# A change to a kernel

A Trainium2 kernel in raw Bass. Each change is traced through the code before it is run; then its result is given, and at the end why.

## The kernel

This version passes the check below. Parts that the changes do not touch are left out, as marked.

~~~python
from contextlib import ExitStack
import numpy as np
import concourse.bass as bass
from concourse import mybir
from concourse.alu_op_type import AluOpType as ALU
ACT = mybir.ActivationFunctionType
AX_X = mybir.AxisListType.X
F32 = mybir.dt.float32
F16 = mybir.dt.float16
I32 = mybir.dt.int32
P = 128
L = 512
T = L // P
D = 128
H = 16
HD = D // H
R = 32
HG = P // R
G = H // HG
# ... lines 20 to 22 left out
NV = HD + 1
# ... lines 24 to 26 left out
E = 4
NE = E + 1
# ... lines 29 to 38 left out
NQKV1 = 3 * D + E
STEPS = [(g, i) for g in range(G) for i in range(T)]
NS = len(STEPS)
SLOTS = NS * HG
BLOCKS_TO = [sum(i + 1 for _, i in STEPS[:n]) for n in range(NS + 1)]
NBLK = BLOCKS_TO[NS]
RING_AT = [0, 512, 1536, 3072]
NPB = 4
# ... lines 47 to 70 stand in the diff
    def at(self, b, k):
        return b * self.per + k
class Schedule:
    def __init__(self, nb):
        self.nb = nb
# ... lines 76 to 92 stand in the diff
                        key = ("qkv", layer, b, p - p0)
                        self.g_ps[key], self.g_taken[key] = ps, taken
                        ps, taken = ps + 1, taken + 1
                if 0 <= p - GATE0 < T:
                    self.g_ps["gate", 0, b, p - GATE0] = ps
                    self.g_ps["up", 0, b, p - GATE0] = ps + 1
                    self.g_taken["gate", 0, b, p - GATE0] = taken
                    self.g_taken["up", 0, b, p - GATE0] = taken + 1
                    ps, taken = ps + 2, taken + 2
                if p in GATE1:
                    self.g_ps["gate", 1, b, GATE1.index(p)] = ps
                    self.g_taken["gate", 1, b, GATE1.index(p)] = taken
                    ps, taken = ps + 1, taken + 1
                if p - 1 in GATE1:
                    self.g_ps["up", 1, b, GATE1.index(p - 1)] = ps
                    self.g_taken["up", 1, b, GATE1.index(p - 1)] = taken
                    ps, taken = ps + 1, taken + 1
    def has(self, b):
# ... lines 111 to 126 stand in the diff
    plan = Schedule(NB)
    has = plan.has
    with ExitStack() as ctx:
        def sb(name, shape, dt=F32):
            return ctx.enter_context(nc.sbuf_tensor(name, shape, dt))
        def signal(name, per=1):
            return Signal(ctx.enter_context(nc.semaphore(name)), per)
# ... lines 134 to 143 left out
        sel_t = sb("sel_t", [P, HG * NV])
# ... lines 145 to 153 left out
        wo_pad_t = sb("wo_pad_t", [P, G, D])
        wgq = sb("wgq", [P, 384])
        wuq = sb("wuq", [P, 384])
        wdq = sb("wdq", [P, 3, D])
        wqkv1_t = sb("wqkv1_t", [P, NQKV1])
        wout1_t = sb("wout1_t", [P, D])
        eg_t = sb("eg_t", [P, NE, I1])
        eu_t = sb("eu_t", [P, NE, I1])
        ed_t = sb("ed_t", [P, NE, 3, D])
# ... lines 163 to 168 left out
        xq = sb("xq", [P, T * D])
        xn1 = xq[:, :].rearrange("p (t d) -> p t d", t=T)
        o_t = xn1
# ... lines 172 to 184 left out
        qkT0 = sb("qkT0", [P, G, 2, L], F16)
# ... lines 186 to 189 left out
        hid = sb("hid", [P, T * I0])
        hqT = sb("hqT", [P, T, 3, P])
        ring = sb("ring", [P, 5120])
        neg_max = sb("neg_max", [P, 2, HG])
        row_sum = sb("row_sum", [P, 2, HG])
        row_rcp = sb("row_rcp", [P, 2, HG])
        pb = sb("pb", [P, NPB, HG * P])
        o_stack = sb("o_stack", [P, G, L])
        lin = sb("lin", [P, NLIN, T, P])
# ... lines 199 to 215 left out
        def bank(k):
            return ps[:, k, :]
# ... lines 218 to 223 left out
        PV, G0, G1, Y = 4, 5, 6, 7
# ... lines 225 to 307 left out
        def block_index(b, m, k):
            return NBLK * b + BLOCKS_TO[m] + k
        def on_scalar(c):
            return c % 2 == 0
        def blocks(ap):
            return ap.rearrange("p (n k) -> p n k", k=FP4)
        block = ctx.enter_context(nc.Block())
        @block.sync
        def _(sp):
# ... lines 317 to 320 left out
            def store(b):
                sp.wait_ge(y_taken.sem, y_taken.at(b, 1 + NE))
# ... lines 323 to 342 left out
        def _(dve):
            def fp4_steps(src, buf, n, done, b):
                amax, step, rcp = (buf[:, k, 0:n] for k in (0, 1, 0))
                dve.tensor_reduce(amax, blocks(src), AX_X, ALU.max, apply_absolute_value=True).then_inc(done.sem, 1)
                dve.wait_ge(done.sem, done.at(b, 1))
                dve.tensor_scalar(step, amax, 1.0 / 6.0, 1e-12, ALU.mult, ALU.max).then_inc(done.sem, 1)
                dve.wait_ge(done.sem, done.at(b, 2))
                dve.reciprocal(rcp, step).then_inc(done.sem, 1)
            def fp4_magic(m, a, done, b):
                dve.tensor_scalar(m.bitcast(I32), a.bitcast(I32), 0x7F800000, None, ALU.bitwise_and).then_inc(done.sem, 1)
                dve.wait_ge(done.sem, done.at(b, 1))
                dve.tensor_scalar(m, m, 1.0, HALF_STEP, ALU.max, ALU.mult).then_inc(done.sem, 1)
# ... lines 355 to 363 left out
            W = hid[:, 0:BW * FP4]
# ... lines 365 to 384 left out
            def rope(b, layer, t):
# ... lines 386 to 388 left out
                elif layer and has(b + 2):
                    dve.wait_ge(qk_ok[0].sem, qk_ok[0].at(b + 2, t + 3))
                src = bank(G0 + t % 2)[:, 0:2 * D].rearrange("p (h x) -> p h x", x=HD)
# ... lines 392 to 400 left out
                if layer:
                    dve.tensor_copy(gl[:, t, :], bank(G0 + t % 2)[:, 3 * D:NQKV1]).then_inc(glog_ok.sem, 1)
            def biased(b, s):
                n, r = divmod(s, HG)
                g, i = STEPS[n]
                w, h = i + 1, HG * g + r
                q = plan.score["score", b, s]
                dve.wait_ge(s_ps.sem, q + 1)
                if r == 0 and NS * b + n >= T:
                    bb, m = divmod(NS * b + n - T, NS)
                    dve.wait_ge(t_ps.sem, plan.turn["probs", bb, m, i] + 1)
                src, dst = bank(score_bank(q))[:, 0:w * P], ring_of(i, r)
                if w <= 2:
                    add = bias_t[:, 1 + h, 256 - w * P:256]
                else:
                    half = w * P // 2
                    src = src.rearrange("p (a n) -> p a n", a=2)
                    dst = dst.rearrange("p (a n) -> p a n", a=2)
                    add = bias_t[:, 0:h + 2:h + 1, 256 - half:256]
                dve.tensor_tensor_reduce(out=dst, in0=src, in1=add, scale=-1.0, scalar=NO_MIN, op0=ALU.add, op1=ALU.min,
                                         accum_out=neg_max[:, n % 2, r:r + 1]).then_inc(s_taken.sem, 1)
            def row_rcp_of(b, m):
                dve.wait_ge(exp_ok.sem, exp_ok.at(b, HG * (m + 1)))
                if NS * b + m >= 2:
                    dve.wait_ge(p_ok.sem, HG * (NS * b + m - 1))
                dve.reciprocal(row_rcp[:, m % 2, :], row_sum[:, m % 2, :]).then_inc(rcp_ok.sem, 1)
            def store_probs(b, m, k):
                c, q = block_index(b, m, k), plan.turn["probs", b, m, k]
                dve.wait_ge(t_ps.sem, q + 1)
                if c >= NPB:
                    dve.wait_ge(pv_ps.sem, c - NPB + 1)
                dve.tensor_scalar(pb[:, c % NPB, :], bank(turn_bank(q)), 0.0, None, ALU.max).then_inc(t_taken[q % 2].sem, 1)
            def store_stack0(b, g):
# ... lines 434 to 441 stand in the diff
                if name == "fx":
                    dve.tensor_copy(x_future[:, b % 2, :], src[:, 0:T - 1]).then_inc(s_taken.sem, 1)
                elif name == "fv":
                    dve.tensor_tensor(v_future[:, :, :], src[:, 0:T - 1].unsqueeze(2).broadcast_to([P, T - 1, H]),
                                      head_of_t[:, :].unsqueeze(1).broadcast_to([P, T - 1, H]), ALU.mult).then_inc(s_taken.sem, 1)
                elif name == "fy":
                    dve.tensor_copy(y_future[0:H, :, :], src[0:H, 0:(T - 1) * D].rearrange("p (i d) -> p i d", d=D)).then_inc(s_taken.sem, 1)
                elif name == "kv":
                    mask = head_mask_t[:, :, :].rearrange("p h c -> p (h c)")
                    dve.tensor_tensor(state_d[:, :] if k else state[:, 0, :], src[:, 0:H * NV], mask, ALU.mult).then_inc(s_taken.sem, 1)
                    dve.wait_ge(s_taken.sem, q + 1)
                    if k:
                        dve.tensor_tensor(state[:, k, :], state[:, k - 1, :], state_d[:, :], ALU.add).then_inc(st_ok.sem, 1)
                elif name == "lin":
                    if k >= NLIN:
                        dve.wait_ge(t_ps.sem, plan.turn["intra", b, (k - NLIN) // HG] + 1)
                    dve.tensor_tensor(lin[:, k % NLIN, :, :], src.rearrange("p (t n) -> p t n", n=P),
                                      tri_t[:, :].unsqueeze(1).broadcast_to([P, T, P]), ALU.mult).then_inc(s_taken.sem, 1)
                else:
                    tot = src[:, 0:H * NV].rearrange("p (h c) -> p h c", c=NV)
                    dve.tensor_scalar(den[:, 0, :], tot[:, :, HD], 1e-6, None, ALU.max).then_inc(den_ok.sem, 1)
                    dve.wait_ge(den_ok.sem, den_ok.at(b, k + 1))
                    dve.reciprocal(den[:, 1, :], den[:, 0, :]).then_inc(dr_ok.sem, 1)
                    dve.wait_ge(dr_ok.sem, dr_ok.at(b, k + 1))
                    dve.tensor_tensor(o_t[:, k, :].rearrange("p (h x) -> p h x", x=HD), tot[:, :, 0:HD],
                                      den[:, 1, :].unsqueeze(2).broadcast_to([P, H, HD]), ALU.mult).then_inc(s_taken.sem, 1)
            def silu0(b, t):
                dve.wait_ge(tanh0_ok.sem, tanh0_ok.at(b, t + 1))
                if has(b - 1):
                    dve.wait_ge(t_ps.sem, plan.turn["hid", b - 1, t] + 1)
                dve.scalar_tensor_tensor(out=hid[:, t * I0:(t + 1) * I0], in0=tanh0[:, t % 2, :], scalar=1.0,
                                         in1=bank(G0)[:, 0:I0], op0=ALU.add, op1=ALU.mult).then_inc(g_taken.sem, 1)
            def hidden0(b, t):
                v = hid[:, t * I0:(t + 1) * I0]
                dve.wait_ge(g_ps.sem, plan.g_ps["up", 0, b, t] + 1)
                dve.wait_ge(g_taken.sem, plan.g_taken["up", 0, b, t])
                dve.scalar_tensor_tensor(out=v, in0=v, scalar=0.5, in1=bank(G1)[:, 0:I0],
                                         op0=ALU.mult, op1=ALU.mult).then_inc(g_taken.sem, 1)
            def silu1(b, u):
                e, c = divmod(u, 3)
# ... lines 482 to 485 left out
                dve.scalar_tensor_tensor(out=h1[0:n, e % 2, c, :], in0=tanh1[0:n, u % 2, :], scalar=1.0,
                                         in1=bank(G0)[0:n, :], op0=ALU.add, op1=ALU.mult).then_inc(g_taken.sem, 1)
            def hidden1(b, u):
                e, c = divmod(u, 3)
# ... lines 490 to 493 left out
                dve.scalar_tensor_tensor(out=v, in0=v, scalar=0.5, in1=bank(G1)[0:n, :],
# ... lines 495 to 542 left out
            def accumulate(b, e):
                dve.wait_ge(y_ps.sem, y_ps.at(b, e + 2))
                y = bank(Y).rearrange("p (t d) -> p t d", t=T)
# ... lines 546 to 558 left out
            def beside(b, p):
# ... lines 560 to 567 left out
                if p == 6:
                    dve.wait_ge(x_scaled.sem, x_scaled.at(b, 1))
                    fp4_magic(x_m[:, :], xq[:, :], x_magic, b)
                if 0 <= p - QKV0 - 1 < T:
                    rope(b, 0, p - QKV0 - 1)
                if 0 <= p - GATE0 - 1 < T:
                    silu0(b, p - GATE0 - 1)
                    hidden0(b, p - GATE0 - 1)
                if p == GATE0 + 8:
                    dve.wait_ge(g_taken.sem, plan.g_taken["up", 0, b, T - 1] + 1)
                    fp4_steps(hid[:, :], q_step, BH, h_step_ok, b)
                if p == GATE0 + 14:
                    dve.wait_ge(h_scaled.sem, h_scaled.at(b, T))
                    fp4_magic(q_m[:, :], hid[:, :], h_magic, b)
                if p == ADD_X1:
                    dve.wait_ge(y_ps.sem, y_ps.at(b, 1))
                    dve.wait_ge(x1_in.sem, x1_in.at(b, 16))
                    dve.tensor_tensor(x1[:, :, :], x1[:, :, :], bank(Y).rearrange("p (t d) -> p t d", t=T),
                                      ALU.add).then_inc(y_taken.sem, 1)
                if p == ADD_X1 + 1:
                    dve.wait_ge(y_taken.sem, y_taken.at(b, 1))
                    norm_stats(b, 1, x1)
                if p == ADD_X1 + 3:
                    if has(b + 2):
                        dve.wait_ge(t_ps.sem, plan.turn["xq", b + 2, 0] + 1)
                    norm(b, 1, x1, xn1)
                if 0 <= p - QKV1 - 1 < T:
                    rope(b, 1, p - QKV1 - 1)
                if 0 <= p - QKV1 - 4 < T:
                    elu_high(b, p - QKV1 - 4)
                if 0 <= p - QKV1 - 2 < T:
                    elu_low(b, p - QKV1 - 2)
                if p == QKV1 + 7:
                    router_a(b)
                if p == QKV1 + 10:
                    router_b(b)
                if p == QKV1 + 12:
                    router_c(b)
                if p - 1 in GATE1:
                    silu1(b, GATE1.index(p - 1))
                if p - 2 in GATE1:
                    hidden1(b, GATE1.index(p - 2))
                for e in range(NE):
                    if p == DOWN1[e] + 5:
                        accumulate(b, e)
# ... lines 613 to 631 stand in the diff
        @block.gpsimd
        def _(pool):
            for k in range(2):
                pool.memset(qx[k][:, :, :, :], 0.0)
                pool.memset(kx[k][:, :, :, :], 0.0)
            pool.memset(vx0[:, :, :, :], 0.0)
            pool.memset(vx1[:, :, :], 0.0).then_inc(s_setp.sem, 1)
            pool.wait_ge(s_setp.sem, 1)
# ... lines 640 to 644 left out
            def times_block(dst, src, v, n, done):
                pool.tensor_tensor(blocks(dst), blocks(src), by_block(v, n), ALU.mult).then_inc(done.sem, 1)
            W, WM = hid[:, 0:BW * FP4], q_m[:, 0:BW * FP4]
# ... lines 648 to 669 left out
            def scale_probs(b, m, r):
                g, i = STEPS[m]
                pool.wait_ge(rcp_ok.sem, rcp_ok.at(b, m + 1))
                e = ring_of(i, r)
                pool.tensor_scalar(e, e, row_rcp[:, m % 2, r:r + 1], tau_row[:, i, HG * g + r:HG * g + r + 1],
# ... lines 675 to 677 left out
            def beside(b, p):
                if p == 1:
                    rstd_of(b, 0)
                if p == 4:
                    pool.wait_ge(x_step_ok.sem, x_step_ok.at(b, 3))
                    if has(b - 3):
                        pool.wait_ge(t_ps.sem, plan.turn["o1", b - 3, 0] + 1)
                    times_block(xq[:, :], xn[:, :, :].rearrange("p t d -> p (t d)"), x_step[:, 0, :], BX, x_scaled)
                if p == 7:
                    pool.wait_ge(x_magic.sem, x_magic.at(b, 2))
                    pool.tensor_tensor(xq[:, :], xq[:, :], x_m[:, :], ALU.add).then_inc(x_fp4.sem, 1)
                if p == 8:
                    pool.wait_ge(x_fp4.sem, x_fp4.at(b, 1))
                    pool.tensor_tensor(xq[:, :], xq[:, :], x_m[:, :], ALU.subtract).then_inc(x_fp4.sem, 1)
                if p == 9:
                    pool.wait_ge(x_fp4.sem, x_fp4.at(b, 2))
                    times_block(xq[:, :], xq[:, :], x_step[:, 1, :], BX, x_fp4)
                if 0 <= p - QKV0 - 2 < T:
                    rope_add(b, 0, p - QKV0 - 2)
                if 0 <= p - QKV0 - 4 < T:
                    stack_low(b, 0, p - QKV0 - 4)
                if 0 <= p - GATE0 - 9 < T:
                    t = p - GATE0 - 9
                    pool.wait_ge(h_step_ok.sem, h_step_ok.at(b, 3))
                    times_block(part(hid, t), part(hid, t), q_step[:, 0, t * NT:(t + 1) * NT], NT, h_scaled)
                if 0 <= p - GATE0 - 15 < T:
                    t = p - GATE0 - 15
                    pool.wait_ge(h_magic.sem, h_magic.at(b, 2))
                    pool.tensor_tensor(part(hid, t), part(hid, t), part(q_m, t), ALU.add).then_inc(h_added.sem, 1)
                if 0 <= p - GATE0 - 19 < T:
                    t = p - GATE0 - 19
                    pool.wait_ge(h_added.sem, h_added.at(b, t + 1))
                    pool.tensor_tensor(part(hid, t), part(hid, t), part(q_m, t), ALU.subtract).then_inc(h_rounded.sem, 1)
# ... lines 711 to 720 left out
            for f, s in plan.slots():
                for b, p in plan.beside(f, s):
                    beside(b, p)
                before = NS * f + s // HG - 1
# ... lines 725 to 727 left out
        def _(act):
            def turned(key, dst, width=L):
                q = plan.turn[key]
                act.wait_ge(t_ps.sem, q + 1)
                act.copy(dst, bank(turn_bank(q))[:, 0:width]).then_inc(t_taken[q % 2].sem, 1)
            def store_v(b, layer, t):
# ... lines 734 to 741 left out
                act.copy(dst[:, 0:H * NV].rearrange("p (h c) -> p h c", c=NV)[:, :, 0:HD],
                         bank(G0 + t % 2)[:, 2 * D:3 * D].rearrange("p (h x) -> p h x", x=HD)).then_inc(g_taken.sem, 1)
            def stack_high(b, layer, t):
                if layer:
                    act.wait_ge(elu_ok.sem, elu_ok.at(b, t + 1))
                else:
                    act.wait_ge(qk_ok[0].sem, qk_ok[0].at(b, t + 1))
                    if t == 0 and has(b - 1):
                        act.wait_ge(t_ps.sem, plan.turn["stack0", b - 1, G - 1] + 1)
# ... lines 751 to 754 left out
            def store_stack1(b, g):
                q = plan.turn["stack1", b, g]
                act.wait_ge(t_ps.sem, q + 1)
                act.copy(qkT1[:, g % 2, :, :], bank16(turn_bank(q)).rearrange("p (a n) -> p a n", a=2)).then_inc(t_taken[q % 2].sem, 1)
            def exp_with_sum(b, s):
                n, r = divmod(s, HG)
                act.wait_ge(s_taken.sem, plan.score["score", b, s] + 1)
                if r == 0 and NS * b + n >= 2:
                    act.wait_ge(rcp_ok.sem, NS * b + n - 1)
                e = ring_of(STEPS[n][1], r)
                act.activation(e, e, ACT.Exp, bias=neg_max[:, n % 2, r:r + 1], scale=-1.0,
                               accum_out=row_sum[:, n % 2, r:r + 1]).then_inc(exp_ok.sem, 1)
            def store_probs(b, m, k):
                c, q = block_index(b, m, k), plan.turn["probs", b, m, k]
                act.wait_ge(t_ps.sem, q + 1)
                if c >= NPB:
                    act.wait_ge(pv_ps.sem, c - NPB + 1)
                act.activation(pb[:, c % NPB, :], bank(turn_bank(q)), ACT.Relu).then_inc(t_taken[q % 2].sem, 1)
            def store_o(b, g):
                act.wait_ge(pv_ps.sem, pv_ps.at(b, BLOCKS_TO[T * (g + 1)]))
                if g == 0 and b:
                    act.wait_ge(y_ps.sem, y_ps.at(b - 1, 1))
                act.copy(o_stack[:, g, :], bank(PV)).then_inc(os_ok.sem, 1)
            def tanh_gate0(b, t):
# ... lines 779 to 781 left out
                elif has(b - 3):
                    act.wait_ge(g_taken.sem, plan.g_taken["gate", 1, b - 3, 3 * NE - 1] + 1)
                act.activation(tanh0[:, t % 2, :], bank(G0)[:, 0:I0], ACT.Tanh, scale=0.5).then_inc(tanh0_ok.sem, 1)
            def tanh_gate1(b, u):
# ... lines 786 to 789 left out
                elif has(b + 2):
                    act.wait_ge(g_taken.sem, plan.g_taken["gate", 0, b + 2, T - 1] + 1)
                elif b:
                    act.wait_ge(g_taken.sem, plan.g_taken["gate", 1, b - 1, 3 * NE - 1] + 1)
                act.activation(tanh1[0:n, u % 2, :], bank(G0)[0:n, :], ACT.Tanh, scale=0.5).then_inc(tanh1_ok.sem, 1)
# ... lines 795 to 797 left out
            def beside(b, p):
                if p == TURN_X:
                    turned(("x", b, 0), xnT[:, :])
                if p == TURN_XQ:
                    turned(("xq", b, 0), xqT[:, :])
                if 0 <= p - QKV0 - 1 < T:
                    store_v(b, 0, p - QKV0 - 1)
                if 0 <= p - QKV0 - 3 < T:
# ... lines 806 to 813 stand in the diff
                if 0 <= p - QKV1 - 1 < T:
                    store_v(b, 1, p - QKV1 - 1)
                if 0 <= p - QKV1 - 3 < T:
                    elu_exp(b, p - QKV1 - 3)
                if 0 <= p - QKV1 - 5 < T:
                    stack_high(b, 1, p - QKV1 - 5)
                if p == QKV1 + 8:
                    act.wait_ge(r_ok.sem, r_ok.at(b, 2))
                    act.activation(gs[:, 0, :, :], gl[:, :, :], ACT.Exp).then_inc(rexp_ok.sem, 1)
                if p in GATE1:
                    tanh_gate1(b, GATE1.index(p))
                if p in STACK1:
                    store_stack1(b, STACK1.index(p))
                if p == TURN_Q32:
                    turned(("q32", b, 0), qT32[:, :])
                if p in INTRA:
                    g = INTRA.index(p)
                    turned(("intra", b, g), nd[:, g, :])
                if p == TURN_O1:
                    turned(("o1", b, 0), oT[:, :])
            for k in range(3):
                act.wait_ge(s_wT.sem, k + 1)
                if k < 2:
                    act.copy((wgq, wuq)[k][:, :], bank(k)[:, 0:384]).then_inc(s_wTs.sem, 1)
                else:
                    act.copy(wdq[:, 0:2, :], bank(2)[:, 0:2 * D].rearrange("p (c d) -> p c d", c=2)).then_inc(s_wTs.sem, 1)
# ... lines 840 to 853 stand in the diff
        def _(pe):
            idf, id16 = identf[:, :], ident16[:, :]
            pe.wait_ge(s_first.sem, N_FIRST)
            pe.wait_ge(s_wqp.sem, 4)
            for k in range(2):
                for c in range(3):
                    last = pe.transpose(bank(k)[:, c * P:(c + 1) * P], hid[:, (3 * k + c) * D:(3 * k + c + 1) * D], idf)
                last.then_inc(s_wT.sem, 1)
            for c, (r0, n) in enumerate(CH0):
                last = pe.transpose(bank(2)[0:n, c * P:(c + 1) * P], hid[:, 6 * D + r0:6 * D + r0 + n], idf)
            last.then_inc(s_wT.sem, 1)
# ... lines 865 to 868 left out
            def score_ticket(key):
                q = plan.score[key]
                if q >= 2:
                    pe.wait_ge(s_taken.sem, q - 1)
                return bank(score_bank(q))
# ... lines 874 to 881 left out
            def turn(key, src):
                o = bank(turn_bank(turn_ticket(key)))
                for t in range(T):
                    last = pe.transpose(o[:, t * P:(t + 1) * P], src(t), idf)
                last.then_inc(t_ps.sem, 1)
            def qkv(b, layer, t):
                w = wqkv1_t if layer else wqkv0_t
                before = plan.g_taken["qkv", layer, b, 0] if t < 2 else plan.g_taken["qkv", layer, b, t] - 1
                if before:
                    pe.wait_ge(g_taken.sem, before)
                if t == 0:
                    wait_turned(("xn1" if layer else "x", b, 0))
                pe.matmul(bank(G0 + t % 2)[:, 0:w.shape[1]], (xn1T if layer else xnT)[:, t * P:(t + 1) * P], w[:, :],
                          start=True, stop=True).then_inc(g_ps.sem, 1)
            def stack(b, layer, g):
                pe.wait_ge(lo_ok[layer].sem, lo_ok[layer].at(b, 2 * T))
                o = bank16(turn_bank(turn_ticket((f"stack{layer}", b, g))))
                for a, v in enumerate((qx[layer], kx[layer])):
                    for t in range(T):
                        last = pe.transpose(o[:, (a * T + t) * P:(a * T + t + 1) * P],
                                            v[:, t, HG * g:HG * (g + 1), :].rearrange("p h r -> p (h r)"), id16)
                last.then_inc(t_ps.sem, 1)
            def scores(b, s):
                n, r = divmod(s, HG)
                g, i = STEPS[n]
                rows = slice(R * r, R * (r + 1))
                if i == 0 and r == 0:
                    wait_turned(("stack0", b, g))
                o = score_ticket(("score", b, s))
                pe.matmul(o[:, 0:(i + 1) * P], qkT0[rows, g, 0, i * P:(i + 1) * P], qkT0[rows, g, 1, 0:(i + 1) * P],
                          start=True, stop=True).then_inc(s_ps.sem, 1)
            def turn_probs(b, m, k):
                i = STEPS[m][1]
                if k == 0:
                    pe.wait_ge(p_ok.sem, p_ok.at(b, HG * (m + 1)))
                o = bank(turn_bank(turn_ticket(("probs", b, m, k))))
                for r in range(HG):
                    last = pe.transpose(o[:, r * P:(r + 1) * P], ring_of(i, r)[:, k * P:(k + 1) * P], idf)
                last.then_inc(t_ps.sem, 1)
            def pv(b, m, k):
                g, i = STEPS[m]
                c = block_index(b, m, k)
                wait_turned(("probs", b, m, k))
                if m == 0 and k == 0:
                    pe.wait_ge(g_taken.sem, plan.g_taken["qkv", 0, b, T - 1] + 1)
                if i == 0 and k == 0 and G * b + g:
                    pe.wait_ge(os_ok.sem, os_ok.at(b, g))
                for r in range(HG):
                    v0 = NV * (HG * g + r)
# ... lines 931 to 938 stand in the diff
                    for j in range(1, T):
                        last = pe.matmul(o[:, 0:T - 1], xn[:, j, :], suffix_t[:, j, :], start=(j == 1), stop=(j == T - 1))
                elif name == "fv":
                    o = score_ticket((name, b, k))
                    pe.wait_ge(s_taken.sem, plan.score["fx", b, 0] + 1)
                    last = pe.matmul(o[:, 0:T - 1], wqkv0_t[:, 2 * D:3 * D], x_future[:, b % 2, :], start=True, stop=True)
                elif name == "fy":
                    o = score_ticket((name, b, k))
                    pe.wait_ge(s_taken.sem, plan.score["fv", b, 0] + 1)
                    for i in range(T - 1):
                        last = pe.matmul(o[0:H, i * D:(i + 1) * D], v_future[:, i, :], wo_t[:, :], start=True, stop=True)
                elif name == "kv":
                    pe.wait_ge(elu_ok.sem, elu_ok.at(b, k + 1))
                    pe.wait_ge(g_taken.sem, plan.g_taken["qkv", 1, b, k] + 1)
                    o = score_ticket((name, b, k))
                    last = pe.matmul(o[:, 0:H * NV], qk[:, k, D:2 * D], vx1[:, k, 0:H * NV], start=True, stop=True)
                elif name == "lin":
                    g, r = divmod(k, HG)
                    rows = slice(R * r, R * (r + 1))
                    if r == 0:
                        wait_turned(("stack1", b, g))
                    o = score_ticket((name, b, k))
                    for t in range(T):
                        ts = slice(t * P, (t + 1) * P)
                        last = pe.matmul(o[:, ts], qkT1[rows, g % 2, 1, ts], qkT1[rows, g % 2, 0, ts], start=True, stop=True)
                else:
                    if k == 0:
                        for g in range(G):
                            wait_turned(("intra", b, g))
                        wait_turned(("q32", b, 0))
                        pe.wait_ge(st_ok.sem, st_ok.at(b, T - 2))
                    o = score_ticket((name, b, k))
                    ts = slice(k * P, (k + 1) * P)
                    if k:
                        pe.matmul(o[:, 0:H * NV], qT32[:, ts], state[:, k - 1, :], start=True, stop=False)
                    for g in range(G):
                        last = pe.matmul(o[:, g * HG * NV:(g + 1) * HG * NV], nd[:, g, ts], sel_t[:, :], start=(k == 0), stop=(g == G - 1 or k == 0))
                last.then_inc(s_ps.sem, 1)
            def gate_up0(b, t):
                if t == 0:
                    wait_turned(("xq", b, 0))
                pe.wait_ge(g_taken.sem, plan.g_taken["gate", 0, b, t])
                pe.matmul(bank(G0)[:, 0:I0], xqT[:, t * P:(t + 1) * P], wgq[:, 0:I0], start=True, stop=True).then_inc(g_ps.sem, 1)
                pe.matmul(bank(G1)[:, 0:I0], xqT[:, t * P:(t + 1) * P], wuq[:, 0:I0], start=True, stop=True).then_inc(g_ps.sem, 1)
            def expert_gate(b, u):
                e, c = divmod(u, 3)
                r0, n = CH1[c]
                pe.wait_ge(g_taken.sem, plan.g_taken["gate", 1, b, u] - (u > 0))
                pe.matmul(bank(G0)[0:n, :], eg_t[:, e, r0:r0 + n], xn1T[:, :], start=True, stop=True).then_inc(g_ps.sem, 1)
            def expert_up(b, u):
                e, c = divmod(u, 3)
# ... lines 990 to 992 left out
                pe.matmul(bank(G1)[0:n, :], eu_t[:, e, r0:r0 + n], xn1T[:, :], start=True, stop=True).then_inc(g_ps.sem, 1)
            def turn_hidden(b, t):
                if t == 0:
                    pe.wait_ge(h_fp4.sem, h_fp4.at(b, T))
                o = bank(turn_bank(turn_ticket(("hid", b, t))))
                for c, (r0, n) in enumerate(CH0):
                    last = pe.transpose(o[0:n, c * P:(c + 1) * P], hid[:, t * I0 + r0:t * I0 + r0 + n], idf)
                last.then_inc(t_ps.sem, 1)
            def down0(b, t):
                if t == 0 and b:
# ... lines 1003 to 1009 stand in the diff
                    pe.wait_ge(s_taken.sem, plan.score["fy", b, 0] + 1)
                ts = slice(t * P, (t + 1) * P)
                o = bank(Y)[:, t * D:(t + 1) * D]
# ... lines 1013 to 1019 stand in the diff
                pe.wait_ge(s_taken.sem, plan.score["lin", b, HG * g + HG - 1] + 1)
                o = bank(turn_bank(turn_ticket(("intra", b, g))))
                for t in range(T):
                    for r in range(HG):
                        v = HG * g + r
                        last = pe.matmul(o[R * r:R * (r + 1), t * P:(t + 1) * P], vx1[:, t, NV * v:NV * v + R],
                                         lin[:, v % NLIN, t, :], start=True, stop=True)
                last.then_inc(t_ps.sem, 1)
            def down1(b, e, t):
                if t == 0:
                    pe.wait_ge(g_taken.sem, plan.g_taken["up", 1, b, 3 * e + 2] + 1)
                    pe.wait_ge(y_taken.sem, y_taken.at(b, e + 1))
                    if e == E:
                        wait_turned(("o1", b, 0))
                o = bank(Y)[:, t * D:(t + 1) * D]
                ts = slice(t * P, (t + 1) * P)
                if e == E:
                    pe.matmul(o, oT[:, ts], wout1_t[:, :], start=True, stop=False)
                for c, (r0, n) in enumerate(CH1):
                    last = pe.matmul(o, h1[0:n, e % 2, c, ts], ed_t[0:n, e, c, :], start=(c == 0 and e < E), stop=(c == 2))
                if t == T - 1:
                    last.then_inc(y_ps.sem, 1)
            def beside(b, p):
                if p == TURN_X:
                    pe.wait_ge(xn_ok[0].sem, xn_ok[0].at(b, T))
                    turn(("x", b, 0), lambda t: xn[:, t, :])
                if 0 <= p - QKV0 < T:
                    qkv(b, 0, p - QKV0)
                if p == TURN_XQ:
                    pe.wait_ge(x_fp4.sem, x_fp4.at(b, 3))
                    turn(("xq", b, 0), lambda t: xq[:, t * D:(t + 1) * D])
                if 0 <= p - GATE0 < T:
# ... lines 1052 to 1064 stand in the diff
                if 0 <= p - QKV1 < T:
                    qkv(b, 1, p - QKV1)
                if p in GATE1:
                    expert_gate(b, GATE1.index(p))
                if p - 1 in GATE1:
                    expert_up(b, GATE1.index(p - 1))
                if p in STACK1:
                    stack(b, 1, STACK1.index(p))
                if p == TURN_Q32:
                    turn(("q32", b, 0), lambda t: qk[:, t, 0:D])
                if p in INTRA:
                    intra(b, INTRA.index(p))
                if p == TURN_O1:
                    pe.wait_ge(s_taken.sem, plan.score["tot", b, T - 1] + 1)
                    turn(("o1", b, 0), lambda t: o_t[:, t, :])
                for e in range(NE):
                    if 0 <= p - DOWN1[e] < T:
                        down1(b, e, p - DOWN1[e])
# ... lines 1083 to 1099 stand in the diff
    f = np.float32
    pos = np.arange(L, dtype=f)
    inv = (1.0 / f(10000.0) ** (np.arange(HD // 2, dtype=f) / f(HD // 2))).astype(f)
    ang = pos[:, None] * inv[None, :]
    c, s = np.cos(ang, dtype=f), np.sin(ang, dtype=f)
    cos = (np.concatenate([c, c], 1) * f(SC)).reshape(T, P, HD).transpose(1, 0, 2)
    sin = (np.concatenate([-s, s], 1) * f(SC)).reshape(T, P, HD).transpose(1, 0, 2)
# ... lines 1107 to 1113 left out
    sel = np.zeros((P, HG, NV), f)
    for r in range(HG):
# ... lines 1116 to 1125 left out
def kernel(**inputs):
# ... lines 1127 to 1134 left out
    wo_pad = np.zeros((G, HG, R, D), np.float32)
    wo_pad[:, :, 0:HD, :] = wo.reshape(G, HG, HD, D)
    s = lambda e, w: np.concatenate([a[f"L1_ffn_{e}"], a[f"L1_ffn_{w}"][None]], 0)
    data = {
        "x": a["L0_attn_x"], "wq": a["L0_attn_Wq"].T, "wk": a["L0_attn_Wk"].T, "wv": a["L0_attn_Wv"].T,
        "wo": wo, "wo_pad": wo_pad.transpose(1, 2, 0, 3).reshape(P, G, D), "bias": bias, "tau": a["L0_attn_tau"],
# ... lines 1141 to 1156 left out
~~~

## The check

Each version is built for the chip and then run in the instruction-level simulator with its race detector on. The run must end, and the outputs must be finite and agree with the reference within bounds. A version can fail by a data race, a semaphore race, a deadlock, NaN or inf, wrong values, a read of memory that it has not written, or a refusal by the build. The simulator fills memory that was never written with NaN and refuses most reads of bytes that still belong to an earlier tile. The race detector takes semaphore waits and drains, with what follows from them, as order. Queue order serves between TensorE's matmuls and transposes, except in the row-tile case below; on another engine it does not order a compute instruction's write after an earlier compute instruction's read, whatever the distance. It also counts as data races, when nothing orders them, two engines on one PSUM bank and 32-partition quadrant, reads included; two matmuls from different row tiles of one tiling mode into one bank and quadrant; and two Pool instructions in which different Q7 cores both read or both write the same 16 partitions, the cores being counted from each operand's start partition. A wait on an engine's compute instruction covers its earlier compute instructions. Most reads of SBUF or PSUM bytes last written under another tensor's name are refused, padding included.

## Change 1, to the kernel above

~~~diff
--- before.py
+++ after.py
@@ -47,24 +47,23 @@
 NLIN = 5
 ATT = SLOTS
 L1 = 2 * SLOTS
-TURN_X, FUTURE_X, QKV0, TURN_XQ, GATE0 = 5, 6, 7, 13, 14
-STACK0 = (20, 36, 52, 68)
-TURN_H, FUTURE_V, FUTURE_Y = ATT + 9, ATT + 13, ATT + 14
-DOWN0, WO, ADD_X1 = L1 + 6, L1 + 10, L1 + 12
-TURN_X1, QKV1 = L1 + 16, L1 + 18
-KV, TURN_Q32 = L1 + 27, L1 + 29
-STACK1 = (L1 + 28, L1 + 32, L1 + 36, L1 + 40)
-LIN = L1 + 30
-INTRA = (L1 + 35, L1 + 39, L1 + 43, L1 + 47)
-TOT, TURN_O1 = L1 + 49, L1 + 55
-GATE1 = [L1 + 23 + 12 * u // 5 for u in range(3 * NE)]
+TURN_X, FUTURE_X, QKV0, TURN_XQ, GATE0 = 5, 7, 7, 13, 14
+STACK0 = (21, 37, 53, 69)
+TURN_H, FUTURE_V, FUTURE_Y = (ATT + 9, ATT + 9, ATT + 11, ATT + 11), ATT + 13, ATT + 15
+WO, ADD_X1 = L1 + 10, L1 + 14
+TURN_X1, QKV1 = L1 + 19, L1 + 20
+KV, TURN_Q32 = (L1 + 27, L1 + 27, L1 + 29), L1 + 33
+STACK1 = (L1 + 31, L1 + 35, L1 + 39, L1 + 43)
+LIN = [L1 + 33 + v // 2 * 2 for v in range(H)]
+INTRA = (L1 + 37, L1 + 41, L1 + 45, L1 + 49)
+TOT, TURN_O1 = (L1 + 51, L1 + 51, L1 + 53, L1 + 53), L1 + 55
+GATE1 = [L1 + 25 + 12 * u // 5 for u in range(3 * NE)]
 DOWN1 = [GATE1[3 * e + 2] + 4 for e in range(NE)]
-TURN_AT = {TURN_X: ("x", 0), TURN_XQ: ("xq", 0), TURN_X1: ("xn1", 0), TURN_Q32: ("q32", 0), TURN_O1: ("o1", 0)}
-TURN_AT |= {p: ("stack0", g) for g, p in enumerate(STACK0)} | {p: ("stack1", g) for g, p in enumerate(STACK1)}
-TURN_AT |= {TURN_H + t: ("hid", t) for t in range(T)} | {p: ("intra", g) for g, p in enumerate(INTRA)}
-EXTRA_AT = {FUTURE_X: ("fx", 0), FUTURE_V: ("fv", 0), FUTURE_Y: ("fy", 0)}
-EXTRA_AT |= {KV + t: ("kv", t) for t in range(T - 1)} | {LIN + v: ("lin", v) for v in range(H)}
-EXTRA_AT |= {TOT + t: ("tot", t) for t in range(T)}
+TURNS = (("x", (TURN_X,)), ("xq", (TURN_XQ,)), ("stack0", STACK0), ("hid", TURN_H), ("xn1", (TURN_X1,)),
+         ("stack1", STACK1), ("q32", (TURN_Q32,)), ("intra", INTRA), ("o1", (TURN_O1,)))
+EXTRAS = (("fx", (FUTURE_X,)), ("fv", (FUTURE_V,)), ("fy", (FUTURE_Y,)), ("kv", KV), ("lin", LIN), ("tot", TOT))
+def at(table, p):
+    return [(name, k) for name, places in table for k, place in enumerate(places) if place == p]
 class Signal:
     def __init__(self, sem, per):
         self.sem, self.per = sem, per
@@ -76,17 +75,15 @@
         self.turn, self.score, self.g_ps, self.g_taken = {}, {}, {}, {}
         ps = taken = 0
         for f, s in self.slots():
-            if self.has(f):
+            if self.has(f) and s % 2 == 0:
                 self.score["score", f, s] = len(self.score)
-            blk = self.block(f, s)
-            if blk:
+                self.score["score", f, s + 1] = len(self.score)
+            for blk in self.blocks(f, s):
                 self.turn[("probs",) + blk] = len(self.turn)
             for b, p in self.beside(f, s):
-                if p in EXTRA_AT:
-                    name, k = EXTRA_AT[p]
+                for name, k in at(EXTRAS, p):
                     self.score[name, b, k] = len(self.score)
-                if p in TURN_AT:
-                    name, k = TURN_AT[p]
+                for name, k in at(TURNS, p):
                     self.turn[name, b, k] = len(self.turn)
                 for layer, p0 in enumerate((QKV0, QKV1)):
                     if 0 <= p - p0 < T:
@@ -111,16 +108,17 @@
         return 0 <= b < self.nb
     def slots(self):
         for f in range(-1, self.nb + 2):
-            for s in range(SLOTS if f <= self.nb else 8):
+            for s in range(SLOTS if f <= self.nb else 4):
                 yield f, s
     def beside(self, f, s):
         return [(b, SLOTS * (f - b + 1) + s) for b in range(f - 2, f + 2) if self.has(b)]
-    def block(self, f, s):
+    def blocks(self, f, s):
         b, m = divmod(NS * f + s // HG - 2, NS)
-        k = s % HG
-        return (b, m, k) if self.has(b) and k <= STEPS[m][1] else None
-    def block_before(self, f, s):
-        return self.block(f, s - 2) if s >= 2 else self.block(f - 1, SLOTS + s - 2)
+        if s % 2 or not self.has(b):
+            return []
+        return [(b, m, k) for k in (s % HG, s % HG + 1) if k <= STEPS[m][1]]
+    def blocks_before(self, f, s):
+        return self.blocks(f, s - 3) if s >= 3 else self.blocks(f - 1, SLOTS + s - 3)
 def build(nc, x, wq, wk, wv, wo, wo_pad, bias, tau, tau_col_in, wg, wu, wd, wqkv1, wout1, eg, eu, ed,
           cos, sin, ident, tri, inv_row, inv_col, head_mask, head_of, suffix, sel, lower, out):
     NB = x.shape[0]
@@ -434,8 +432,7 @@
                 q = plan.turn["stack0", b, g]
                 dve.wait_ge(t_ps.sem, q + 1)
                 dve.tensor_copy(qkT0[:, g, :, :], bank16(turn_bank(q)).rearrange("p (a n) -> p a n", a=2)).then_inc(t_taken[q % 2].sem, 1)
-            def from_scores(b, p):
-                name, k = EXTRA_AT[p]
+            def from_scores(b, name, k):
                 q = plan.score[name, b, k]
                 src = bank(score_bank(q))
                 dve.wait_ge(s_ps.sem, q + 1)
@@ -613,19 +610,19 @@
             for f, s in plan.slots():
                 if f == 0 and s == 0:
                     dve.wait_ge(s_late.sem, N_LATE)
-                if has(f):
+                if has(f) and s % 2 == 0:
                     biased(f, s)
+                    biased(f, s + 1)
                 for b, p in plan.beside(f, s):
-                    if p in EXTRA_AT:
-                        from_scores(b, p)
-                before = NS * f + s // HG - 1
-                if s % HG == 0 and has(before // NS):
-                    row_rcp_of(*divmod(before, NS))
+                    for name, k in at(EXTRAS, p):
+                        from_scores(b, name, k)
                 for b, p in plan.beside(f, s):
                     beside(b, p)
-                blk = plan.block(f, s)
-                if blk and not on_scalar(block_index(*blk)):
-                    store_probs(*blk)
+                if s % HG == HG - 1 and has(f):
+                    row_rcp_of(f, s // HG)
+                for blk in plan.blocks(f, s):
+                    if not on_scalar(block_index(*blk)):
+                        store_probs(*blk)
                 for b, p in plan.beside(f, s):
                     if p in STACK0:
                         store_stack0(b, STACK0.index(p))
@@ -806,8 +803,7 @@
                     stack_high(b, 0, p - QKV0 - 3)
                 if 0 <= p - GATE0 < T:
                     tanh_gate0(b, p - GATE0)
-                if 0 <= p - TURN_H < T:
-                    t = p - TURN_H
+                for name, t in at((("hid", TURN_H),), p):
                     turned(("hid", b, t), hqT[:, t, :, :].rearrange("p c n -> p (c n)"), 3 * P)
                 if p == TURN_X1:
                     turned(("xn1", b, 0), xn1T[:, :])
@@ -840,14 +836,15 @@
                     act.copy(wdq[0:CH0[2][1], 2, :], bank(2)[0:CH0[2][1], 2 * D:3 * D]).then_inc(s_wTs.sem, 1)
             act.wait_ge(s_setp.sem, 4)
             for f, s in plan.slots():
-                if has(f):
+                if has(f) and s % 2 == 0:
                     exp_with_sum(f, s)
-                blk = plan.block(f, s)
-                if blk and on_scalar(block_index(*blk)):
-                    store_probs(*blk)
-                done = plan.block_before(f, s)
-                if done and STEPS[done[1]][1] == T - 1 and done[2] == T - 1:
-                    store_o(done[0], STEPS[done[1]][0])
+                    exp_with_sum(f, s + 1)
+                for blk in plan.blocks(f, s):
+                    if on_scalar(block_index(*blk)):
+                        store_probs(*blk)
+                for b, m, k in plan.blocks_before(f, s):
+                    if STEPS[m][1] == T - 1 and k == T - 1:
+                        store_o(b, STEPS[m][0])
                 for b, p in plan.beside(f, s):
                     beside(b, p)
         @block.tensor
@@ -931,8 +928,7 @@
                     last = pe.matmul(bank(PV)[R * r:R * (r + 1), i * P:(i + 1) * P], vx0[:, b % 2, k, v0:v0 + R],
                                      pb[:, c % NPB, r * P:(r + 1) * P], start=(k == 0), stop=(k == i))
                 last.then_inc(pv_ps.sem, 1)
-            def into_scores(b, p):
-                name, k = EXTRA_AT[p]
+            def into_scores(b, name, k):
                 if name == "fx":
                     pe.wait_ge(xn_ok[0].sem, xn_ok[0].at(b, T))
                     o = score_ticket((name, b, k))
@@ -1003,7 +999,7 @@
                     pe.wait_ge(y_taken.sem, y_taken.at(b, 0))
                 wait_turned(("hid", b, t))
                 for c, (r0, n) in enumerate(CH0):
-                    pe.matmul(bank(Y)[:, t * D:(t + 1) * D], hqT[0:n, t, c, :], wdq[0:n, c, :], start=(t == 0 and c == 0), stop=False)
+                    pe.matmul(bank(Y)[:, t * D:(t + 1) * D], hqT[0:n, t, c, :], wdq[0:n, c, :], start=(c == 0), stop=False)
             def attention_out(b, t):
                 if t == 0:
                     pe.wait_ge(os_ok.sem, os_ok.at(b, G))
@@ -1013,7 +1009,7 @@
                 if t < T - 1:
                     pe.matmul(o, tau_future[:, ts], y_future[:, t, :], start=False, stop=False)
                 for g in range(G):
-                    last = pe.matmul(o, o_stack[:, g, ts], wo_pad_t[:, g, :], start=False, stop=(t == T - 1 and g == G - 1))
+                    last = pe.matmul(o, o_stack[:, g, ts], wo_pad_t[:, g, :], start=False, stop=(g == G - 1))
                 if t == T - 1:
                     last.then_inc(y_ps.sem, 1)
             def intra(b, g):
@@ -1052,13 +1048,11 @@
                     gate_up0(b, p - GATE0)
                 if p in STACK0:
                     stack(b, 0, STACK0.index(p))
-                if 0 <= p - TURN_H < T:
-                    turn_hidden(b, p - TURN_H)
-                if 0 <= p - DOWN0 < T:
-                    down0(b, p - DOWN0)
-                if p - WO in (0, 1):
-                    attention_out(b, 2 * (p - WO))
-                    attention_out(b, 2 * (p - WO) + 1)
+                for name, t in at((("hid", TURN_H),), p):
+                    turn_hidden(b, t)
+                if 0 <= p - WO < T:
+                    down0(b, p - WO)
+                    attention_out(b, p - WO)
                 if p == TURN_X1:
                     pe.wait_ge(xn_ok[1].sem, xn_ok[1].at(b, T))
                     turn(("xn1", b, 0), lambda t: xn1[:, t, :])
@@ -1083,17 +1077,16 @@
             for f, s in plan.slots():
                 if f == 0 and s == 0:
                     pe.wait_ge(s_late.sem, N_LATE)
-                if has(f):
+                if has(f) and s % 2 == 0:
                     scores(f, s)
+                    scores(f, s + 1)
                 for b, p in plan.beside(f, s):
-                    if p in EXTRA_AT:
-                        into_scores(b, p)
-                blk = plan.block(f, s)
-                if blk:
+                    for name, k in at(EXTRAS, p):
+                        into_scores(b, name, k)
+                for blk in plan.blocks(f, s):
                     turn_probs(*blk)
-                done = plan.block_before(f, s)
-                if done:
-                    pv(*done)
+                for blk in plan.blocks_before(f, s):
+                    pv(*blk)
                 for b, p in plan.beside(f, s):
                     beside(b, p)
 def shape_constants():
~~~

### Trace

1. Hunks in order.
- Constants: `FUTURE_X`, `STACK0`, `TURN_H`, `ADD_X1`, layer 1 places and `GATE1` move. `DOWN0` goes. `LIN`, `KV` and `TOT` become lists with two entries per slot.
- Tables: `TURN_AT` and `EXTRA_AT` become `TURNS`, `EXTRAS` and `at`.
- `Schedule`: scores are numbered in pairs on even s, and `blocks` gives up to two probability blocks on even s. `blocks_before` lags 3 slots, and the tail runs 4 slots instead of 8.
- DVE: `from_scores` takes a name. Biased scores come in pairs, and `row_rcp_of` moves to s % 4 == 3, after `beside`.
- ACT: the hid copies into `hqT` follow the new `TURN_H`. Exps are paired, and `store_o` loops over blocks.
- PE: `into_scores` takes a name. `down0` starts at each t and `attention_out` stops at each t. Both are issued at `WO + t`. Scores, turns and pv are looped.

2. Numbers: T = 4, H = 16, HG = 4, G = 4, NS = 16, SLOTS = 64, ATT = 64, L1 = 128. In frame f, `beside` gives b = f-1 place 128+s, b = f place 64+s and b = f+1 place s, in ascending b.

3. Do plan and engines number tickets alike? The plan takes score s, score s+1, the blocks, then per b the extras and turns in table order. PE does scores, extras, `turn_probs`, then per b the turns in the order x, xq, stack0, hid, xn1, stack1, q32, intra, o1. `TURNS` lists that same order. The score and turn counters are separate. DVE consumes scores in the same order. This closes.

4. Is the tail long enough? `GATE1[14]` = 128+25+33 = 186, so `DOWN1[4]` = 190 and the last accumulate is at 195. For b = nb-1 place 195 is f = nb+1, s = 3, inside the 4 slots. The last blocks are at f = nb, s = 6, with pv at s = 9. Closed.

5. Does the reciprocal move deadlock? Step m's exps are issued by ACT at slots 4m and 4m+2, and DVE waits for `exp_ok` at 4m+3. `p_ok` is wanted for step m-2. The start of Pool's dispatch is printed, with `before = NS*f + s//HG - 1`, but its call is left out; by that index the work lies in slots 4m-4 to 4m-1. The exp of step n waits for `rcp_ok` >= NS*b+n-1, the reciprocal of step n-2. No cycle shows.

6. Does `pb` with four buffers hold? Blocks at s, s+2 and s+4 take up to two buffers each, and the pv for s is at s+3. The store at s+4 waits `pv_ps >= c - NPB + 1`, already issued. `store_o` for a group falls at s % 4 == 1 and the next group's first pv two slots later, guarded by `os_ok`. Closed.

7. Does the lin ring of 5 deadlock? Lin 5 is at slot 37 and DVE waits for intra 0. PE issues intra 0 in that slot's `beside`, after lin 4 and lin 5. Intra 0 needs only lin 3 taken and its turn ticket. Lin 9 with intra 1 (slot 41) and lin 13 with intra 2 (slot 45) have the same form. Closed.

8. Two tot in one slot: does `den[:, 1]` get rewritten under a read? The reciprocal for k+1 waits for `den_ok`, whose instruction comes after tot k's multiply, so the wait covers that read. Closed. For kv, `state[:, 0]` is waited for through kv 0's own `s_taken` q+1.

9. Bank Y: `start=(c == 0)` at each t clears the written bits of the whole 2 KiB bank. As the Trainium skill's PSUM page says, only bits are cleared and not data. Column block t-1 got its three down0 and all its attention matmuls before t starts, so nothing is lost. The last is at place 141 and `ADD_X1` is 142 behind `y_ps`. Closed.

10. Who else uses what `down0` reads? It reads `hqT[0:n, t, c, :]`, declared `sb("hqT", [P, T, 3, P])`, with one copy and no b index. ACT writes it by `turned(("hid", b, t), hqT[:, t, :, :]...)` at `TURN_H`. Before the change, down0 of b-1 sat at 128+6+t, slots 6 to 9 of frame f = b. The hid turns of b sat at 64+9+t, slots 9 to 12 of the same frame. Every read came first on PE, and ACT's wait on `t_ps` covered it.

11. After the change, down0 of b-1 is at 128+10+t, slots 10 to 13 of f = b. The turns of b are at slots 9, 9, 11 and 11. For t = 0, PE issues the turns hid(b, 0) and hid(b, 1) in slot 9, then `down0(b-1, 0)` in slot 10. ACT may copy `hqT[:, 0]` of b as soon as `t_ps` passes, since `turned` has no other wait. For t = 1 the read is in slot 11, again after the slot 9 turn.

12. Does something order that copy with the read? `down0(b-1, 0)` waits for `y_taken` and `wait_turned(("hid", b-1, 0))`, a count from the previous frame. A `turn_ticket` two turns later could make PE see the new copy. At slot 10, `blocks(f, 10)` gives m = 0, whose i is 0, and k = 2, 3 are both above it, so no turn is issued. Scores 10 and 11 wait for `s_taken`, raised by DVE for scores 8 and 9, which does not follow ACT's slot 9 copies. `os_ok` is waited for after this down0, and ACT's `store_o` precedes the copies anyway. In the other direction, ACT's wait on hid(b, 0)'s turn covers only PE work before slot 9. Nothing orders the write with the read.

13. Even with the copy first, the read would take batch b's hidden values for batch b-1, so order alone would leave wrong values. Both need at least two batches. The size of `NB` is not printed, but branches such as `has(b - 3)` and `b % 2` buffers are written for several.

14. Forecast: an unordered ACT write and PE read of `hqT[:, 0]`, and of `hqT[:, 1]`, stands in every frame with a previous batch, on every schedule. The detector reports it ahead of the value comparison, where wrong values would follow. The remaining places closed as far as printed.

Verdict before the run: it fails with a data race (chance of passing: 4 in 100).

### Result

The version failed with a data race.

~~~text
RaceCondition: Single-core race (core 0)
READ(hqT) without proper synchronization with prior op WRITE(hqT) which is Activation instruction #146, but this READ is only synchronized with Activation instructions through #144.
Prior Instruction I-14497 : ACT TensorCopy wait:S[turned_in_psum]>=59 out=[dt.float32@hqT_set:[[1536, 128], [1, 384]]] in=[dt.float32@ps_set+1024:[[4096, 128], [1, 384]]]  update:S[turned_taken_0]++1
Current Instruction I-20710 :  PE Matmult wait:S[turned_taken_0]>=5 out=[dt.float32@ps_set+3584:[[4096, 128], [1, 128]]] in=[dt.float32@wdq_set:[[384, 128], [1, 128]], dt.float32@hqT_set:[[1536, 128], [1, 128]]] start_tensor_calc=True stop_tensor_calc=False tile_size=(128, 128) tile_position=(0, 0) 
~~~

## Trying a fix

Steps 11 and 12 found it: I-14497 is ACT's `hqT[:, 0]` copy, I-20710 `down0`'s t = 0, c = 0 read, which is synchronized with ACT only through #144, not #146. Each turn must follow the previous batch's read; moving `TURN_H` needs no second buffer.

~~~diff
--- before.py
+++ after.py
@@ -50,5 +50,5 @@
 TURN_X, FUTURE_X, QKV0, TURN_XQ, GATE0 = 5, 7, 7, 13, 14
 STACK0 = (21, 37, 53, 69)
-TURN_H, FUTURE_V, FUTURE_Y = (ATT + 9, ATT + 9, ATT + 11, ATT + 11), ATT + 13, ATT + 15
+TURN_H, FUTURE_V, FUTURE_Y = (ATT + 11, ATT + 11, ATT + 13, ATT + 13), ATT + 13, ATT + 15
 WO, ADD_X1 = L1 + 10, L1 + 14
 TURN_X1, QKV1 = L1 + 19, L1 + 20
~~~

The old reads sit in slots 10 to 13 and the new turns in 11, 11, 13, 13. In a shared slot the older batch goes first, so each `t_ps` wait covers the matching read. Slot 13 now also holds `xq` of b+1, numbered after both hid turns on every side. `silu0` reuses `hid` from slot 15, still later. What remains is a second fault behind left-out lines, such as an overlap from the moved layer 1 places. Chance of passing: 80 in 100.

The patched version passed the check.

The run confirms that moving the `TURN_H` places clears the report and that no second fault shows; it was not run on a chip. The patch cures the fault: each hid turn now follows the older batch's read of the same t. It gives up the hid turns' earlier slots, two later than the change put them, but keeps them in pairs. Another place to mend is `hqT` itself, with a batch index, but only if space is first freed elsewhere in the kernel.

## Why change 1 failed

A wait on a compute instruction covers that instruction, the compute instructions its engine was given before it, and what those had waited for. It does not cover a read that is issued later. In the starting kernel, down0 of the older batch came before the turns, so ACT's `t_ps` wait covered each read. A chip would be harmed too: the Trainium skill's page "Trainium Architecture — The Big Picture" calls unsynchronised concurrent access to the same memory a real hazard, and the old hidden values would be lost wherever ACT's copy lands before the read.

The trace in hindsight. Steps 11 and 12 decided it, by comparing read slots with turn slots and checking waits in between.

Four details are false, and none touches the verdict. Step 1 says "`LIN`, `KV` and `TOT` become lists with two entries per slot"; `KV` is `(L1 + 27, L1 + 27, L1 + 29)`, one entry in its last slot. Step 2 leaves out b = f-2 at place 192+s, which `range(f - 2, f + 2)` includes and which step 4 uses for place 195. Step 5 puts Pool's work for step m in slots 4m-4 to 4m-1; `before = NS * f + s // HG - 1` equals m within a frame when s // HG is m+1, so it is slots 4m+4 to 4m+7, after the reciprocal at 4m+3.

Step 14 is too broad on `hqT[:, 1]`, which it calls unordered in every frame with a previous batch. Where batch b+1 exists, PE issues `qkv(b+1, 0, 3)` in slot 10, and its `g_taken` wait needs ACT's `store_v` of t = 1. ACT issues that one in slot 9, after batch b's hid copies. The t = 1 read in slot 11 is then ordered after the copy and takes wrong data. It is unordered only in the frame of the last batch. The t = 0 read comes before that wait, so the reported race is untouched.

Step 14 also leaves out t = 2 and 3. There the slot 12 turn tickets likely make PE wait for the slot 11 copies, giving ordered reads of wrong data (not run; `turn_ticket` is left out). The patched version moves those two turns as well, to slot 13. The result settles step 13's doubt: more than one batch is built. Step 5 rested partly on left-out Pool lines.

To carry over. When a reader is moved to later slots in a kernel that overlaps batches, compare, for each single-copy buffer and each index, the reader's slot with the slot where the next batch's producer is issued; the producer's wait protects only reads issued before the instruction that it waits for, unless another wait orders them.
